# A change to a kernel

A Trainium2 kernel in Tile for eight cores. Each change is traced through the code before it is run; then its result is given, and at the end why.

## The inputs

From the reference program:

~~~python
kernel_name = 'mk_seq_postln_d1_jaxref_r8_83b021'
~~~

The reference program's inputs, by name, type and shape, before any split over the cores:

~~~text
L0_attn_embeddings: bfloat16 [8, 512, 128]
L0_attn_W_Q: bfloat16 [128, 128]
L0_attn_W_K: bfloat16 [128, 128]
L0_attn_W_V: bfloat16 [128, 128]
L0_ffn_gate_w: bfloat16 [128, 8]
L0_ffn_gate_b: bfloat16 [8]
L0_ffn_w1: bfloat16 [8, 128, 512]
L0_ffn_b1: bfloat16 [8, 512]
L0_ffn_w2: bfloat16 [8, 512, 128]
L0_ffn_b2: bfloat16 [8, 128]
L0_ffn_ln_g: bfloat16 [128]
L0_ffn_ln_b: bfloat16 [128]
~~~

## The kernel

This version passes the check below.

~~~python
import concourse.bass as bass
import concourse.tile as tile
from concourse import mybir
from concourse.libnrt import (
    PhysicalAddress,
    get_dma_mask_from_physical,
    logical_to_physical_core_id,
)
F32 = mybir.dt.float32
BF16 = mybir.dt.bfloat16
ALU = mybir.AluOpType
ACT = mybir.ActivationFunctionType
AX = mybir.AxisListType
ET = mybir.EngineType
NEG = -1.0e30
EPS = 1e-5
TEMP = 0.9
def input_shard_spec():
    return {"L0_attn_embeddings": (("core_a", "core_b", "hbm"), None, None)}
def _bcast(ap, parts):
    a = ap.unsqueeze(0)
    return a.broadcast_to([parts, *a.shape[1:]])
def kernel(tc, ins, outs):
    nc = tc.nc
    V, S, T, G = nc.vector, nc.scalar, nc.tensor, nc.gpsimd
    emb = ins["L0_attn_embeddings"]
    out = outs[0]
    scale = 1.0 / float(128.0) ** 0.5
    with (
        tc.sbuf_pool(name="const", bufs=1) as cp,
        tc.sbuf_pool(name="work", bufs=4) as wk,
        tc.sbuf_pool(name="hid", bufs=3) as hp,
        tc.psum_pool(name="ps", bufs=1) as ps,
    ):
        uid = [0]
        def bank(n):
            uid[0] += 1
            return ps.tile([128, 512], F32, name=f"b{uid[0]}", offset=2048 * n)
        def bankh(n):
            uid[0] += 1
            return ps.tile([128, 1024], BF16, name=f"b{uid[0]}", offset=2048 * n)
        def big(n):
            uid[0] += 1
            return ps.tile([128, 2, 512], F32, name=f"b{uid[0]}", offset=4096 * n)
        x_sb = cp.tile([128, 4, 128], BF16, name="x_sb")
        wq = cp.tile([128, 128], BF16, name="wq")
        wk_ = cp.tile([128, 128], BF16, name="wk")
        wva = cp.tile([128, 144], BF16, name="wva")
        gw = cp.tile([128, 8], BF16, name="gw")
        gb = cp.tile([1, 8], BF16, name="gb")
        w1 = cp.tile([128, 8, 512], BF16, name="w1")
        w1p = cp.tile([128, 8, 512], BF16, name="w1p")
        w2 = cp.tile([128, 8, 4, 128], BF16, name="w2")
        b2 = cp.tile([16, 2, 128], BF16, name="b2")
        lng = cp.tile([128, 128], BF16, name="lng")
        lnb = cp.tile([128, 128], BF16, name="lnb")
        w1d = ins["L0_ffn_w1"]
        w2d = ins["L0_ffn_w2"]
        def load_w1(es):
            nc.sync.dma_start(out=w1[:, es], in_=w1d[es].rearrange("e d f -> d e f"))
        def load_w2(es):
            nc.sync.dma_start(out=w2[:, es], in_=w2d[es].rearrange("e (p q) d -> p e q d", q=4))
        V.memset(b2[:], 0.0)
        nc.sync.dma_start(out=x_sb[:], in_=emb[0].rearrange("(c p) d -> p c d", p=128))
        nc.sync.dma_start(out=wq[:], in_=ins["L0_attn_W_Q"][:, :])
        nc.sync.dma_start(out=wk_[:], in_=ins["L0_attn_W_K"][:, :])
        nc.sync.dma_start(out=wva[:, 0:128], in_=ins["L0_attn_W_V"][:, :])
        nc.sync.dma_start(out=gw[:], in_=ins["L0_ffn_gate_w"][:, :])
        load_w1(slice(0, 2))
        nc.sync.dma_start(out=gb[:], in_=ins["L0_ffn_gate_b"][:].unsqueeze(0))
        load_w1(slice(2, 4))
        nc.sync.dma_start(out=w1p[127:128].rearrange("o e f -> o (e f)"),
                          in_=ins["L0_ffn_b1"][:, :].rearrange("e f -> (e f)").unsqueeze(0))
        load_w2(slice(0, 2))
        load_w1(slice(4, 8))
        load_w2(slice(2, 4))
        load_w2(slice(4, 8))
        for k in range(2):
            nc.sync.dma_start(out=b2[8 * k:8 * k + 8, k], in_=ins["L0_ffn_b2"][:, :])
        nc.sync.dma_start(out=lnb[:], in_=_bcast(ins["L0_ffn_ln_b"][:], 128))
        nc.sync.dma_start(out=lng[:], in_=_bcast(ins["L0_ffn_ln_g"][:], 128))
        gath = [cp.tile([128, 7, 128], BF16, name=f"gath{c}") for c in range(4)]
        groups = [list(range(8))]
        with (
            tc.collective(replica_groups=groups, shared_outs=[g[:] for g in gath], sems=4) as cc,
            tc.manual_schedule(engines={ET.PE, ET.Activation, ET.DVE, ET.Pool}),
        ):
            recv = cc.sems
            negones = cp.tile([128, 128], BF16, name="negones")
            V.memset(negones[:], -1.0)
            ident = cp.tile([128, 128], BF16, name="ident")
            V.memset(ident[:], 0.0)
            dummy = cp.tile([128, 1], F32, name="dummy")
            V.memset(dummy[:], 0.0)
            S.activation(dummy[:], dummy[:], ACT.Exp)
            G.affine_select(out=ident[:], in_=ident[:], compare_op=ALU.not_equal, fill=1.0,
                            base=0, pattern=[[-1, 128]], channel_multiplier=1)
            wide = negones[:].unsqueeze(1).broadcast_to([128, 2, 128])
            wt = bank(7)
            def warm(k):
                for _ in range(k):
                    T.matmul(wt[:, 0:256].rearrange("p (a b) -> p a b", b=128), negones[:], wide)
            warm(10)
            maskq = cp.tile([128, 128], BF16, name="maskq")
            V.memset(maskq[:], 0.0)
            G.affine_select(out=maskq[:], in_=maskq[:], compare_op=ALU.is_ge, fill=NEG,
                            base=0, pattern=[[-1, 128]], channel_multiplier=1)
            maskk = cp.tile([128, 128], BF16, name="maskk")
            V.memset(maskk[:], 0.0)
            G.affine_select(out=maskk[:], in_=maskk[:], compare_op=ALU.is_ge, fill=NEG,
                            base=0, pattern=[[1, 128]], channel_multiplier=-1)
            a0 = cp.tile([128, 128], BF16, name="a0")
            G.affine_select(out=a0[:], in_=ident[:], compare_op=ALU.not_equal, fill=-1.0,
                            base=-127, pattern=[[0, 128]], channel_multiplier=1)
            ones = cp.tile([128, 128], BF16, name="ones")
            V.memset(ones[:], 1.0)
            mhalf = cp.tile([128, 1], F32, name="mhalf")
            V.memset(mhalf[:], -0.5)
            va = cp.tile([128, 4, 137], BF16, name="va")
            V.memset(va[:, :, 136:137], 1.0)
            x1b = cp.tile([128, 4, 128], BF16, name="x1b")
            V.memset(x1b[:, :, 127:128], 1.0)
            tieb = cp.tile([128, 8], F32, name="tieb")
            for e in range(8):
                V.memset(tieb[:, e:e + 1], -1e-6 * e)
            xt = cp.tile([128, 512], BF16, name="xt")
            qt = cp.tile([128, 512], BF16, name="qt")
            kt = cp.tile([128, 512], BF16, name="kt")
            for a in range(2):
                xt_ps = bankh(a)
                hs = slice(a * 256, a * 256 + 256)
                for b in range(2):
                    T.transpose(xt_ps[:, b * 128:(b + 1) * 128], x_sb[:, 2 * a + b, :], ident[:])
                (V.tensor_copy if a == 0 else S.copy)(xt[:, hs], xt_ps[:, 0:256])
            warm(2)
            for a in range(2):
                hs = slice(a * 256, a * 256 + 256)
                q_ps = bank(2 + 2 * a)
                T.matmul(q_ps[:, 0:256], wq[:], xt[:, hs])
                S.copy(qt[:, hs], q_ps[:, 0:256])
                k_ps = bank(3 + 2 * a)
                T.matmul(k_ps[:, 0:256], wk_[:], xt[:, hs])
                V.tensor_copy(kt[:, hs], k_ps[:, 0:256])
            xe = cp.tile([128, 4, 136], F32, name="xe")
            G.tensor_copy(xe[:, :, 0:128], x_sb[:])
            sp = [None] * 4
            m = [wk.tile([128, 1], F32, name="m") for _ in range(4)]
            dg = [wk.tile([128, 128], BF16, name="dg") for _ in range(4)]
            pt = [wk.tile([128, 512], BF16, name="pt") for _ in range(4)]
            def qi(i):
                return qt[:, i * 128:(i + 1) * 128]
            def s_mm(i):
                n = (i + 1) * 128
                T.matmul(sp[i][0], qi(i), kt[:, 0:n], start=True, stop=False)
                T.matmul(sp[i][0][:, n - 128:n], ident[:], maskq[:], start=False, stop=True)
            def s_max(i):
                V.reduce_max(m[i][:], sp[i][0], axis=AX.X)
                V.tensor_scalar(dg[i][:], ident[:], m[i][:], None, ALU.mult)
            def st_mm(i):
                st = sp[i][1]
                for j in range(i + 1):
                    sj = st[:, j * 128:(j + 1) * 128]
                    T.matmul(sj, kt[:, j * 128:(j + 1) * 128], qi(i), start=True, stop=False)
                    if j == i:
                        T.matmul(sj, ident[:], maskk[:], start=False, stop=False)
                    T.matmul(sj, negones[:], dg[i][:], start=False, stop=True)
            def exps(i):
                S.activation(pt[i][:, 0:(i + 1) * 128], sp[i][1], ACT.Exp, scale=scale)
            def prep(e, wp):
                T.matmul(wp, a0[:], w1[:, e, :])
            def prep_out(e, wp):
                S.copy(w1p[0:127, e, :], wp[0:127])
            def s_bank(n, i):
                return bank(n)[:, 0:(i + 1) * 128]
            def prep1(e, n):
                wp = bank(n)
                prep(e, wp[:])
                prep_out(e, wp[:])
            wvt_ps = bankh(6)
            T.transpose(wvt_ps[:, 0:128], wva[:, 0:128], ident[:])
            wvt = cp.tile([128, 128], BF16, name="wvt")
            S.copy(wvt[:], wvt_ps[:, 0:128])
            G.tensor_copy(wva[:, 136:144], gw[:])
            sp[0] = (s_bank(0, 0), s_bank(4, 0))
            sp[1] = (s_bank(1, 1), s_bank(5, 1))
            s_mm(0)
            s_max(0)
            s_mm(1)
            s_max(1)
            sm_ps = bank(6)
            T.matmul(sm_ps[:, 0:8], wvt[:], gw[:])
            T.matmul(sm_ps[:, 8:16], ones[:], gw[:])
            T.matmul(sm_ps[:, 16:24], ones[0:1, :], gb[:])
            S.copy(wva[:, 128:136], sm_ps[:, 0:8])
            csgb = cp.tile([128, 16], F32, name="csgb")
            S.copy(csgb[:], sm_ps[:, 8:24])
            G.tensor_tensor(csgb[:, 8:16], csgb[:, 8:16], tieb[:], ALU.add)
            sp[2] = (s_bank(2, 2), s_bank(0, 2))
            s_mm(2)
            s_max(2)
            st_mm(0)
            exps(0)
            sp[3] = (s_bank(3, 3), s_bank(1, 3))
            s_mm(3)
            def vproj(a):
                v_ps = bank(6 + a)
                for b in range(2):
                    c = 2 * a + b
                    T.matmul(v_ps[:, b * 144:b * 144 + 144], xt[:, c * 128:(c + 1) * 128], wva[:])
                v3 = v_ps[:, 0:288].rearrange("p (b n) -> p b n", b=2)
                S.copy(va[:, 2 * a:2 * a + 2, 0:136], v3[:, :, 0:136])
                S.copy(xe[:, 2 * a:2 * a + 2, 128:136], v3[:, :, 136:144])
            vproj(0)
            st_mm(1)
            exps(1)
            y = cp.tile([128, 4, 136], F32, name="y")
            mv = cp.tile([128, 4, 2], F32, name="mv")
            rstd = cp.tile([128, 4], F32, name="rstd")
            x1T = cp.tile([128, 4, 128], BF16, name="x1T")
            logit = cp.tile([128, 4, 8], F32, name="logit")
            m8 = cp.tile([128, 4, 8], F32, name="m8")
            p = cp.tile([128, 4, 8], F32, name="p")
            acc = cp.tile([128, 4, 128], F32, name="acc")
            xb = cp.tile([128, 4, 128], F32, name="xb")
            op = [None] * 4
            def pv(i, n):
                op[i] = bank(n)
                for j in range(i + 1):
                    T.matmul(op[i][:, 0:137], pt[i][:, j * 128:(j + 1) * 128], va[:, j, :],
                             start=(j == 0), stop=(j == i))
            def ln1(i):
                V.scalar_tensor_tensor(y[:, i, :], xe[:, i, :], op[i][:, 136:137], op[i][:, 0:136],
                                       ALU.mult, ALU.add)
                er2 = wk.tile([128, 1], F32, name="er2")
                S.activation(er2[:], op[i][:, 136:137], ACT.Square, scale=EPS ** 0.5)
                yield
                bs = wk.tile([128, 6], F32, name="bs")
                V.bn_stats(bs[:], y[:, i, 0:128])
                yield
                V.bn_aggr(mv[:, i, :], bs[:])
                yield
                ve = wk.tile([128, 1], F32, name="ve")
                V.tensor_scalar(ve[:], mv[:, i, 1:2], er2[:], None, ALU.add)
                G.tensor_tensor(rstd[:, i:i + 1], ve[:], mhalf[:], ALU.pow)
                yield
                V.tensor_scalar(x1b[:, i, 0:127], y[:, i, 0:127], mv[:, i, 0:1], rstd[:, i:i + 1],
                                ALU.subtract, ALU.mult)
                yield
            def x1t_mm(i, n, copy):
                tp = bankh(n)
                T.transpose(tp[:, 0:128], x1b[:, i, :], ident[:])
                copy(x1T[:, i, :], tp[:, 0:128])
            def gate(a, n0, n1):
                t2 = slice(2 * a, 2 * a + 2)
                sh = [128, 2, 8]
                cs = csgb[:, 0:8].unsqueeze(1).broadcast_to(sh)
                gbb = csgb[:, 8:16].unsqueeze(1).broadcast_to(sh)
                lg = logit[:, t2, :]
                V.tensor_tensor(lg, cs, mv[:, t2, 0:1].broadcast_to(sh), ALU.mult)
                yield
                V.tensor_tensor(lg, y[:, t2, 128:136], lg, ALU.subtract)
                yield
                V.tensor_tensor(lg, lg, rstd[:, t2].unsqueeze(2).broadcast_to(sh), ALU.mult)
                yield
                V.tensor_tensor(lg, lg, gbb, ALU.add)
                yield
                for i in (2 * a, 2 * a + 1):
                    V.max(m8[:, i, :], logit[:, i, :])
                yield
                nb = wk.tile([128, 2], F32, name="nb")
                V.tensor_tensor(nb[:], m8[:, t2, 0], m8[:, t2, 1], ALU.add)
                kp = wk.tile(sh, F32, name="kp")
                V.tensor_tensor(kp[:], lg, m8[:, t2, 1:2].broadcast_to(sh), ALU.is_ge)
                yield
                z = wk.tile(sh, F32, name="z")
                V.scalar_tensor_tensor(z[:], lg, 2.0, nb[:].unsqueeze(2).broadcast_to(sh), ALU.mult, ALU.subtract)
                th = wk.tile(sh, F32, name="th")
                S.activation(th[:], z[:], ACT.Tanh, scale=0.5 / TEMP)
                G.tensor_scalar(th[:], th[:], 0.5, 0.5, ALU.mult, ALU.add)
                yield
                V.tensor_tensor(p[:, t2, :], kp[:], th[:], ALU.mult)
                pb = wk.tile([128, 16], BF16, name="pb")
                G.tensor_copy(pb[:].rearrange("p (a e) -> p a e", a=2), p[:, t2, :])
                yield
                tp = bankh(n0)
                T.transpose(tp[0:16, 0:128], pb[:], ident[:])
                pT = wk.tile([16, 128], BF16, name="pT")
                S.copy(pT[:], tp[0:16, 0:128])
                yield
                bp = bank(n1)
                T.matmul(bp[:, 0:256], pT[:], b2[:].rearrange("k a d -> k (a d)"))
                S.copy(acc[:, t2, :], bp[:, 0:256].rearrange("p (a d) -> p a d", a=2))
                yield
            def resid(i):
                G.tensor_scalar(xb[:, i, :], y[:, i, 0:128], mv[:, i, 0:1], rstd[:, i:i + 1], ALU.subtract, ALU.mult)
                G.tensor_tensor(xb[:, i, :], xb[:, i, :], lnb[:], ALU.add)
            w1q = w1p[:].rearrange("d e (p q) -> d e q p", q=4)
            hps, hsb = {}, {}
            def ffn1(i, a, n):
                h_ps = big(n)
                for b in range(2):
                    for f in range(4):
                        T.matmul(h_ps[:, b, f * 128:(f + 1) * 128], w1q[:, 2 * a + b, f, :], x1T[:, i, :])
                h = hp.tile([128, 2, 512], BF16, name="h")
                S.activation(h[:], h_ps[:], ACT.Gelu)
                hsb[i, a] = h
            def ffn2(i, a, n):
                h = hsb[i, a]
                y_ps = bank(n)
                for b in range(2):
                    e = 2 * a + b
                    for f in range(4):
                        T.matmul(y_ps[:, b * 128:(b + 1) * 128], h[:, b, f * 128:(f + 1) * 128], w2[:, e, f, :],
                                 start=(f == 0), stop=(f == 3))
                for b in range(2):
                    e = 2 * a + b
                    V.scalar_tensor_tensor(acc[:, i, :], y_ps[:, b * 128:(b + 1) * 128], p[:, i, e:e + 1],
                                           acc[:, i, :], ALU.mult, ALU.add)
            def stats(src):
                bs = wk.tile([128, 6], F32, name="bs")
                V.bn_stats(bs[:], src)
                yield
                mv2 = wk.tile([128, 2], F32, name="mv2")
                V.bn_aggr(mv2[:], bs[:])
                yield
                ve = wk.tile([128, 1], F32, name="ve")
                V.tensor_scalar(ve[:], mv2[:, 1:2], EPS, None, ALU.add)
                rs2 = wk.tile([128, 1], F32, name="rs2")
                G.tensor_tensor(rs2[:], ve[:], mhalf[:], ALU.pow)
                return mv2, rs2
            def finish(i):
                t = wk.tile([128, 128], F32, name="t")
                mv2, rs2 = yield from stats(acc[:, i, :])
                V.scalar_tensor_tensor(t[:], acc[:, i, :], mv2[:, 0:1], lng[:], ALU.subtract, ALU.mult)
                yield
                V.scalar_tensor_tensor(t[:], t[:], rs2[:], xb[:, i, :], ALU.mult, ALU.add)
                yield
                mv3, rs3 = yield from stats(t[:])
                yield
                res = wk.tile([128, 128], BF16, name="res")
                V.tensor_scalar(res[:], t[:], mv3[:, 0:1], rs3[:], ALU.subtract, ALU.mult)
                ts = slice(i * 128, (i + 1) * 128)
                for arm in tc.SwitchCoreId([ET.Pool, ET.SP], n=256):
                    rank = arm.logical % 8
                    base = arm.logical - rank
                    if rank:
                        dst = logical_to_physical_core_id(base, arm.node_id_4)
                        pa = PhysicalAddress.from_phys(dst, node_id=arm.node_id_4)
                        cc.remote_dma(
                            gath[i][:, rank - 1], res[:], remote_sem=recv[i], pid=pa.pnc, routing_id=pa.rid,
                            dma_engine_mask=get_dma_mask_from_physical(arm.pa.phys, dst),
                        )
                    else:
                        cc.wait_entry_barrier(synchronizes=[gath[i][:]])
                        nc.sync.dma_start(out=out[0, ts], in_=res[:])
                        inc = sum(
                            get_dma_mask_from_physical(
                                logical_to_physical_core_id(base + k, arm.node_id_4), arm.pa.phys
                            ).bit_count()
                            for k in range(1, 8)
                        )
                        cc.wait_inc(recv[i], inc, acquire=[gath[i][:]])
                        nc.sync.dma_start(out=out[1:8, ts].rearrange("r p d -> p r d"), in_=gath[i][:])
                yield
            def run(*gens):
                live = list(gens)
                while live:
                    for g in list(live):
                        if next(g, g) is g:
                            live.remove(g)
            def some(queue, k):
                while queue and k:
                    if next(queue[0], queue) is queue:
                        queue.pop(0)
                    else:
                        k -= 1
            L = [ln1(i) for i in range(4)]
            def go(g, k=1):
                for _ in range(k):
                    next(g, None)
            vproj(1)
            prep1(0, 4)
            pv(0, 6)
            go(L[0])
            st_mm(2)
            exps(2)
            prep1(1, 5)
            s_max(3)
            go(L[0])
            pv(1, 7)
            go(L[0])
            st_mm(3)
            exps(3)
            S.activation(dummy[:], dummy[:], ACT.Gelu)
            go(L[1])
            go(L[0])
            go(L[1], 3)
            pv(2, 4)
            go(L[2])
            prep1(2, 2)
            prep1(3, 3)
            go(L[0])
            x1t_mm(0, 5, V.tensor_copy)
            pv(3, 6)
            go(L[1])
            x1t_mm(1, 7, V.tensor_copy)
            go(L[3])
            ffn1(0, 0, 0)
            g0, g1 = gate(0, 6, 7), gate(1, 6, 7)
            go(g0, 2)
            go(L[2])
            go(g0)
            go(L[2])
            go(g0)
            go(L[3])
            go(g0)
            go(L[2])
            go(g0)
            go(L[3])
            go(g0)
            go(L[3])
            w45 = big(1)
            for e in range(4, 6):
                prep(e, w45[:, e - 4])
                prep_out(e, w45[:, e - 4])
            ffn1(0, 1, 2)
            go(g0, 3)
            w67 = big(0)
            for e in range(6, 8):
                prep(e, w67[:, e - 6])
                prep_out(e, w67[:, e - 6])
            ffn1(0, 2, 1)
            ffn2(0, 0, 6)
            go(L[2])
            x1t_mm(2, 7, S.copy)
            go(L[3])
            ffn1(0, 3, 2)
            ffn2(0, 1, 6)
            x1t_mm(3, 7, S.copy)
            for i in range(4):
                resid(i)
            steps = [(i, a) for i in range(4) for a in range(4)]
            queue = [g1]
            for n in range(2, 16):
                if n < 14:
                    ffn1(*steps[n + 2], (n + 1) % 3)
                ffn2(*steps[n], 6 + n % 2)
                some(queue, 3)
                if steps[n][1] == 3:
                    queue.append(finish(steps[n][0]))
            some(queue, 99)
~~~

## The check

Each version is built for the chip and then run in the instruction-level simulator with its race detector on. The run must end, and the outputs must be finite and agree with the reference within bounds. A version can fail by a data race, a semaphore race, a deadlock, NaN or inf, wrong values, a read of memory that it has not written, or a refusal by the build. The simulator fills memory that was never written with NaN and refuses most reads of bytes that still belong to an earlier tile. Tile gives a tile its slot at its first write; tiles of one tag take their slots in the order in which the code first writes them, while other ready work may be reordered; a deadlock over slots is found when the kernel is built. The race detector takes semaphore waits and drains, with what follows from them, as order. Queue order serves between TensorE's matmuls and transposes, except in the row-tile case below; on another engine it does not order a compute instruction's write after an earlier compute instruction's read, whatever the distance. It also counts as data races, when nothing orders them, two engines on one PSUM bank and 32-partition quadrant, reads included; two matmuls from different row tiles of one tiling mode into one bank and quadrant; and two Pool instructions in which different Q7 cores both read or both write the same 16 partitions, the cores being counted from each operand's start partition. A wait on an engine's compute instruction covers its earlier compute instructions. Most reads of SBUF or PSUM bytes last written under another tensor's name are refused, padding included.

## Change 1, to the kernel above

~~~diff
--- before.py
+++ after.py
@@ -64,9 +64,9 @@
         nc.sync.dma_start(out=x_sb[:], in_=emb[0].rearrange("(c p) d -> p c d", p=128))
         nc.sync.dma_start(out=wq[:], in_=ins["L0_attn_W_Q"][:, :])
         nc.sync.dma_start(out=wk_[:], in_=ins["L0_attn_W_K"][:, :])
+        load_w1(slice(0, 2))
         nc.sync.dma_start(out=wva[:, 0:128], in_=ins["L0_attn_W_V"][:, :])
         nc.sync.dma_start(out=gw[:], in_=ins["L0_ffn_gate_w"][:, :])
-        load_w1(slice(0, 2))
         nc.sync.dma_start(out=gb[:], in_=ins["L0_ffn_gate_b"][:].unsqueeze(0))
         load_w1(slice(2, 4))
         nc.sync.dma_start(out=w1p[127:128].rearrange("o e f -> o (e f)"),
@@ -170,6 +170,7 @@
                 T.matmul(wp, a0[:], w1[:, e, :])
             def prep_out(e, wp):
                 S.copy(w1p[0:127, e, :], wp[0:127])
+            w1q = w1p[:].rearrange("d e (p q) -> d e q p", q=4)
             def s_bank(n, i):
                 return bank(n)[:, 0:(i + 1) * 128]
             def prep1(e, n):
@@ -187,6 +188,7 @@
             s_max(0)
             s_mm(1)
             s_max(1)
+            prep1(0, 3)
             sm_ps = bank(6)
             T.matmul(sm_ps[:, 0:8], wvt[:], gw[:])
             T.matmul(sm_ps[:, 8:16], ones[:], gw[:])
@@ -232,7 +234,7 @@
                 V.scalar_tensor_tensor(y[:, i, :], xe[:, i, :], op[i][:, 136:137], op[i][:, 0:136],
                                        ALU.mult, ALU.add)
                 er2 = wk.tile([128, 1], F32, name="er2")
-                S.activation(er2[:], op[i][:, 136:137], ACT.Square, scale=EPS ** 0.5)
+                V.tensor_scalar(er2[:], op[i][:, 136:137], EPS, op[i][:, 136:137], ALU.mult, ALU.mult)
                 yield
                 bs = wk.tile([128, 6], F32, name="bs")
                 V.bn_stats(bs[:], y[:, i, 0:128])
@@ -304,6 +306,7 @@
                 h = hp.tile([128, 2, 512], BF16, name="h")
                 S.activation(h[:], h_ps[:], ACT.Gelu)
                 hsb[i, a] = h
+            yb = {}
             def ffn2(i, a, n):
                 h = hsb[i, a]
                 y_ps = bank(n)
@@ -312,9 +315,11 @@
                     for f in range(4):
                         T.matmul(y_ps[:, b * 128:(b + 1) * 128], h[:, b, f * 128:(f + 1) * 128], w2[:, e, f, :],
                                  start=(f == 0), stop=(f == 3))
+                yb[i, a] = y_ps
+            def combine(i, a):
                 for b in range(2):
                     e = 2 * a + b
-                    V.scalar_tensor_tensor(acc[:, i, :], y_ps[:, b * 128:(b + 1) * 128], p[:, i, e:e + 1],
+                    V.scalar_tensor_tensor(acc[:, i, :], yb[i, a][:, b * 128:(b + 1) * 128], p[:, i, e:e + 1],
                                            acc[:, i, :], ALU.mult, ALU.add)
             def stats(src):
                 bs = wk.tile([128, 6], F32, name="bs")
@@ -378,37 +383,40 @@
             def go(g, k=1):
                 for _ in range(k):
                     next(g, None)
+            w3 = bank(3)
+            def prepa(e, n):
+                wp = bank(n)
+                prep(e, wp[:])
+                return wp[:]
             vproj(1)
-            prep1(0, 4)
             pv(0, 6)
-            go(L[0])
             st_mm(2)
+            prep1(1, 5)
             exps(2)
-            prep1(1, 5)
             s_max(3)
-            go(L[0])
+            prep1(2, 4)
             pv(1, 7)
-            go(L[0])
             st_mm(3)
             exps(3)
             S.activation(dummy[:], dummy[:], ACT.Gelu)
+            go(L[0], 2)
             go(L[1])
+            go(L[0], 2)
+            go(L[1])
+            pv(2, 5)
+            prep(3, w3[:])
+            go(L[1], 2)
+            go(L[2])
             go(L[0])
-            go(L[1], 3)
-            pv(2, 4)
-            go(L[2])
-            prep1(2, 2)
-            prep1(3, 3)
-            go(L[0])
-            x1t_mm(0, 5, V.tensor_copy)
-            pv(3, 6)
+            x1t_mm(0, 6, V.tensor_copy)
+            pv(3, 4)
+            ffn1(0, 0, 0)
+            prep_out(3, w3[:])
             go(L[1])
             x1t_mm(1, 7, V.tensor_copy)
             go(L[3])
-            ffn1(0, 0, 0)
-            g0, g1 = gate(0, 6, 7), gate(1, 6, 7)
-            go(g0, 2)
-            go(L[2])
+            ffn1(1, 0, 1)
+            g0, g1 = gate(0, 4, 4), gate(1, 4, 5)
             go(g0)
             go(L[2])
             go(g0)
@@ -417,35 +425,64 @@
             go(L[2])
             go(g0)
             go(L[3])
+            go(g0, 2)
+            go(L[2])
+            go(L[3])
             go(g0)
+            w4 = prepa(4, 5)
+            ffn2(0, 0, 6)
+            ffn1(0, 1, 0)
+            prep_out(4, w4)
+            go(g0, 3)
+            combine(0, 0)
+            ffn1(1, 1, 1)
+            w5 = prepa(5, 5)
+            ffn2(1, 0, 7)
+            combine(1, 0)
+            prep_out(5, w5)
+            ffn1(0, 2, 0)
+            go(L[2])
             go(L[3])
-            w45 = big(1)
-            for e in range(4, 6):
-                prep(e, w45[:, e - 4])
-                prep_out(e, w45[:, e - 4])
-            ffn1(0, 1, 2)
-            go(g0, 3)
-            w67 = big(0)
-            for e in range(6, 8):
-                prep(e, w67[:, e - 6])
-                prep_out(e, w67[:, e - 6])
-            ffn1(0, 2, 1)
-            ffn2(0, 0, 6)
-            go(L[2])
-            x1t_mm(2, 7, S.copy)
-            go(L[3])
-            ffn1(0, 3, 2)
             ffn2(0, 1, 6)
-            x1t_mm(3, 7, S.copy)
+            combine(0, 1)
+            go(g1, 2)
+            w6 = prepa(6, 4)
+            prep_out(6, w6)
+            ffn1(1, 2, 1)
+            x1t_mm(2, 5, S.copy)
+            w7 = prepa(7, 5)
+            prep_out(7, w7)
+            ffn2(1, 1, 7)
+            combine(1, 1)
+            go(g1, 2)
+            x1t_mm(3, 4, S.copy)
+            ffn1(0, 3, 0)
+            ffn2(0, 2, 6)
+            combine(0, 2)
+            go(g1, 3)
+            ffn1(1, 3, 1)
+            ffn2(1, 2, 7)
+            combine(1, 2)
+            go(g1, 9)
             for i in range(4):
                 resid(i)
+            ffn1(2, 0, 2)
+            ffn2(0, 3, 6)
+            combine(0, 3)
+            queue = [finish(0)]
+            some(queue, 4)
+            ffn1(2, 1, 0)
+            ffn2(1, 3, 7)
+            combine(1, 3)
+            queue.append(finish(1))
+            some(queue, 4)
             steps = [(i, a) for i in range(4) for a in range(4)]
-            queue = [g1]
-            for n in range(2, 16):
+            for n in range(8, 16):
                 if n < 14:
-                    ffn1(*steps[n + 2], (n + 1) % 3)
+                    ffn1(*steps[n + 2], (n + 3) % 3)
                 ffn2(*steps[n], 6 + n % 2)
-                some(queue, 3)
+                combine(*steps[n])
+                some(queue, 4)
                 if steps[n][1] == 3:
                     queue.append(finish(steps[n][0]))
             some(queue, 99)
~~~

### Trace

1. Hunks, in order.
- `load_w1(slice(0, 2))` moves ahead of the `wva` and `gw` loads on the sync queue.
- `w1q` is also bound earlier, as a view only.
- `prep1(0, 3)` is added after `s_max(1)`: PSUM bank 3, `w1p` expert 0.
- `er2` moves from ScalarE to a `V.tensor_scalar` that reads `op[i]` twice.
- `ffn2` is split: it stores `yb[i, a] = y_ps`, and `combine` does the accumulation.
- `w3 = bank(3)` and `prepa` are added; the attention tail changes its banks.
- The gates become `gate(0, 4, 4)` and `gate(1, 4, 5)`; chunks 0 and 1 are interleaved.
- `resid`, `finish(0)` and `finish(1)` are placed by hand; the loop runs from 8 with `(n + 3) % 3`.

2. Moved load. Does any DMA lose an order it needs? `w1[:, 0:2]`, `wva` and `gw` are disjoint tiles, each written by its own DMA, and Tile makes the semaphores for their readers. `w1q` depends only on `w1p`, which exists by then. Nothing here touches data.

3. `prep1(0, 3)`. Bank 3 held `k_ps` of a=0, whose only reader, `V.tensor_copy(kt[:, hs], ...)`, stands earlier. The matmul reads `a0` (written by Pool earlier) and `w1[:, 0]` (DMA). `prep_out` reads `wp[0:127]` before `s_mm(3)` first writes `sp[3][0]` on bank 3. Row 127 of `w1p` is written by its DMA, so every byte of expert 0 has a writer.

4. `er2`. The instruction is `(op * EPS) * op` on column 136, which equals the old `Square` with `scale=EPS ** 0.5`. Is it legal? The Trainium skill's PSUM page limits VectorE to one PSUM tensor input and says that pointer scalars do not count; here there is one tensor and one `[P, 1]` fp32 pointer beside an fp32 immediate. Both start at partition 0, so no quadrant mismatch arises. `er2` goes to SBUF. Its reader `V.tensor_scalar(ve...)` is a true dependency on the same engine; Tile tracks it.

5. Attention tail by bank.
- `pv(0, 6)`: bank 6 held `v_ps` of a=0, copied in `vproj(0)`.
- `st_mm(2)` on bank 0: `sp[0][0]` was read by `s_max(0)`.
- `prep1(1, 5)`: `sp[1][1]` was read by `exps(1)`.
- `prep1(2, 4)`: `sp[0][1]` was read by `exps(0)`.
- `pv(1, 7)`: `v_ps` of a=1 was copied in `vproj(1)`.
- `st_mm(3)` on bank 1: `sp[1][0]` was read by `s_max(1)`, and `dg[3]` comes from `s_max(3)` above.
- `pv(2, 5)`: `prep_out(1)` precedes.

6. Does `w3 = bank(3)`, created while `sp[3][0]` is still live, make a slot cycle? A tile takes its slot at its first write, `prep(3, w3[:])`. The last reader of `sp[3][0]`, `s_max(3)`, comes before that. Between `prep(3, ...)` and `prep_out(3, w3[:])` nothing writes bank 3: `pv(3, 4)` is bank 4, `x1t_mm(0, 6)` is bank 6, and `ffn1(0, 0, 0)` is `big(0)`, banks 0 and 1. `ffn1(1, 0, 1)`, banks 2 and 3, follows the copy. No cycle.

7. Generator counts. `ln1` has five steps.
- L0: 2+2+1 = 5, then `x1t_mm(0, 6)`.
- L1: 1+1+2+1 = 5, then `x1t_mm(1, 7)`.
- The two unprinted lines between the last hunks are old `go(L[3])` and `go(g0)`, seen in the full kernel.
- L2: 1 (after `pv(2, 5)`), then 2, 3, the added 4, and 5 before `ffn2(0, 1, 6)`.
- L3: 1, the unprinted 2, then 3, the added 4, and the kept `go(L[3])` as 5.
- So `x1b[:, 2]` and `x1b[:, 3]` precede `x1t_mm(2, 5, ...)` and `x1t_mm(3, 4, ...)`.

The `op` reads are all in step 1, so `op[0]` frees bank 6 before `x1t_mm(0, 6)`, `op[1]` bank 7 before `x1t_mm(1, 7)`, `op[2]` bank 5 before `w4`, and `op[3]` bank 4 before the gate.

8. Gate 0 has ten steps. The calls give 1, 2, 3 (unprinted), 4, then 5 and 6 from `go(g0, 2)`, 7 from the kept `go(g0)`, and 8, 9, 10 from `go(g0, 3)`. Step 3 needs `rstd` of 0 and 1: L0 and L1 have finished. With `n0 = n1 = 4`, can `bp` overwrite `tp`? `S.copy(pT[:], tp[0:16, 0:128])` lies between, and the `bp` matmul reads `pT`, so the transpose and the K=16 matmul are ordered through ScalarE. `p` and `acc[:, 0:2]` exist before `combine(0, 0)`.

9. Split `ffn2`: can `y_ps` be overwritten before `combine`? Between `ffn2(0, 0, 6)` and `combine(0, 0)` come `big(0)`, bank 4 twice, and a copy from bank 5; bank 6 is untouched. Later pairs follow closely: 7, 6, 7, 6, 7, each combined before the next write of that bank. Bank 6 held `tp` of x1t 0 and bank 7 that of x1t 1, both copied.

10. Banks 4 and 5 afterwards. `w4` on 5 is copied before `w5` on 5; `w5` is copied before `x1t_mm(2, 5)`, whose copy precedes `w7`. Bank 4: `bp`, `w6`, `tp` of x1t 3, then gate 1's `tp`. Gate 1 runs 2+2+3 = 7, and `go(g1, 9)` does 8, 9, 10 and then ends harmlessly through `next(g, None)`. Its `bp` on bank 5 follows the copy of `w7`, and `acc` is copied out before `ffn1(2, 0, 2)` takes `big(2)`, banks 4 and 5.

11. Tag `h`, three slots. The write order is (0,0), (1,0), (0,1), (1,1), (0,2), (1,2), (0,3), (1,3), (2,0), (2,1). The fourth, (1,1), needs (0,0) read: `ffn2(0, 0, 6)` is earlier. (0,2) needs `ffn2(1, 0, 7)`: earlier. (1,2) needs `ffn2(0, 1, 6)`, (0,3) needs `ffn2(1, 1, 7)`, (1,3) needs `ffn2(0, 2, 6)`, (2,0) needs `ffn2(1, 2, 7)`, (2,1) needs `ffn2(0, 3, 6)`: all earlier. No deadlock on `h`.

12. Experts and weights. `ffn1(0, 1, 0)` needs experts 2 and 3, copied by `prep1(2, 4)` and `prep_out(3, ...)`. `ffn1(0, 2, 0)` follows `prep_out(5, w5)`; `ffn1(0, 3, 0)` follows `prep_out(7, w7)`.

13. Loop. n=8: `ffn1(2, 2)` in `big(2)`, slot of (1,3), already read; `ffn2(2, 0)` in bank 6. n=11: `ffn1(3, 1)` in `big(2)`, `ffn2(2, 3)` in bank 7, `finish(2)` appended. n=13 issues `steps[15]`; n=14 and 15 only drain. At most three `h` tiles are live. Every one of the 16 pairs is combined once, and `finish(i)` follows `combine(i, 3)`.

14. `finish`. It has eight yields, so two `some(queue, 4)` calls complete chunk 0; the queue is served head first, so the sends keep the order 0, 1, 2, 3 on the same `recv[i]`. `resid` for all chunks, and so `xb`, precedes `finish(0)`. The `wk` tags rotate through four slots with their readers earlier in program order.

15. Weighing. No fault was found. The riskiest new access is the early-made `w3` on bank 3, closed by `s_max(3)` standing before `prep(3, w3[:])` and `prep_out(3, w3[:])` before `ffn1(1, 0, 1)`. The residual doubt is the builder's view of the mixed immediate and PSUM pointer in `er2`. A pass is expected.

Verdict before the run: it passes the check (chance of passing: 88 in 100).

### Result

The version passed the check.

## Why change 1 passed

A near version read memory that it had not written, or went out of bounds:

~~~text
concourse.bass_interp.WorkerFailure: Worker process crashed during simulation: 1 (exit code 1), 2 (exit code 1), 3 (exit code 1), 4 (exit code 1), 5 (exit code 1), 6 (exit code 1), 7 (exit code 1), 8 (exit code 1)
Worker 1 raised RuntimeError: Attempt to read data for sbuf tensor acc_296 (id: 58) accessed memory that's uninitialized
(The other workers' errors are in this exception's `raised`, and on stderr.)
~~~

From that version to this one:

~~~diff
--- before.py
+++ after.py
@@ -307,4 +307,5 @@
                 S.activation(h[:], h_ps[:], ACT.Gelu)
                 hsb[i, a] = h
+            yb = {}
             def ffn2(i, a, n):
                 h = hsb[i, a]
@@ -315,7 +316,9 @@
                         T.matmul(y_ps[:, b * 128:(b + 1) * 128], h[:, b, f * 128:(f + 1) * 128], w2[:, e, f, :],
                                  start=(f == 0), stop=(f == 3))
+                yb[i, a] = y_ps
+            def combine(i, a):
                 for b in range(2):
                     e = 2 * a + b
-                    V.scalar_tensor_tensor(acc[:, i, :], y_ps[:, b * 128:(b + 1) * 128], p[:, i, e:e + 1],
+                    V.scalar_tensor_tensor(acc[:, i, :], yb[i, a][:, b * 128:(b + 1) * 128], p[:, i, e:e + 1],
                                            acc[:, i, :], ALU.mult, ALU.add)
             def stats(src):
@@ -432,7 +435,9 @@
             prep_out(4, w4)
             go(g0, 3)
+            combine(0, 0)
             ffn1(1, 1, 1)
             w5 = prepa(5, 5)
             ffn2(1, 0, 7)
+            combine(1, 0)
             prep_out(5, w5)
             ffn1(0, 2, 0)
@@ -440,4 +445,6 @@
             go(L[3])
             ffn2(0, 1, 6)
+            combine(0, 1)
+            go(g1, 2)
             w6 = prepa(6, 4)
             prep_out(6, w6)
@@ -447,17 +454,25 @@
             prep_out(7, w7)
             ffn2(1, 1, 7)
+            combine(1, 1)
+            go(g1, 2)
             x1t_mm(3, 4, S.copy)
             ffn1(0, 3, 0)
             ffn2(0, 2, 6)
+            combine(0, 2)
+            go(g1, 3)
             ffn1(1, 3, 1)
             ffn2(1, 2, 7)
+            combine(1, 2)
+            go(g1, 9)
             for i in range(4):
                 resid(i)
             ffn1(2, 0, 2)
             ffn2(0, 3, 6)
-            queue = [g1, finish(0)]
+            combine(0, 3)
+            queue = [finish(0)]
             some(queue, 4)
             ffn1(2, 1, 0)
             ffn2(1, 3, 7)
+            combine(1, 3)
             queue.append(finish(1))
             some(queue, 4)
@@ -467,4 +482,5 @@
                     ffn1(*steps[n + 2], (n + 3) % 3)
                 ffn2(*steps[n], 6 + n % 2)
+                combine(*steps[n])
                 some(queue, 4)
                 if steps[n][1] == 3:
~~~

The deciding place is the first read of `acc[:, 0, :]`. Its only earlier writer is step 10 of `g0`: `S.copy(acc[:, t2, :], ...)`. `ffn2(0, 0, 6)` stands before `go(g0, 3)`, which runs steps 8 to 10; `p` is written in step 8. Here `ffn2` issues only matmuls and keeps `yb[i, a] = y_ps`; `combine(0, 0)`, placed after `go(g0, 3)`, does the read.

In the near version `V.scalar_tensor_tensor(acc[:, i, :], y_ps...` was still inside `ffn2`, so `acc` was read first. The message names `acc_296` as uninitialized. It does not name the instruction; that call, in `ffn2(0, 0, 6)`, is the first in the code to read `acc`. Tile follows the order in which the code writes accesses, so a later copy cannot serve an earlier read.

A second such place is in the code: near `queue = [g1, finish(0)]` with two `some(queue, 4)` gives `g1` 8 of 10 steps before the loop's first `ffn2`, on chunk 2. Here 2 + 2 + 3 calls and `go(g1, 9)` finish it. That later read is not run.

The rule, no read before a write, comes from the check and the message.

The trace in hindsight. The forecast was right. Step 8 decided it: its count of 10 gate steps is correct (1 to 4, 5 and 6, 7, then 8 to 10), and it places `p` and `acc[:, 0:2]` before `combine(0, 0)`. Step 10 does the same for gate 1 with 2 + 2 + 3 and `go(g1, 9)`. Step 15 put the greatest risk at `w3`; the near run broke at the order of `acc`, and no run shown breaks `w3`.

The unprinted lines in step 7 can be read in the full kernel. The pass settles, for builder and simulator, the doubt over `er2` with an immediate and a PSUM pointer scalar; on a chip it is not run.

To carry over. When work is moved ahead of a generator that initialises its accumulator, count the generator's steps up to the initialising write and check that the first accumulate is issued after it, for each chunk.
